# A change to a kernel

A Trainium2 kernel in Tile for eight cores. Each change is traced through the code before it is run; then its result is given, and at the end why.

## The inputs

From the reference program:

~~~python
kernel_name = 'mk_xattn_ffn_d1_seqx_r4_475a6a'
~~~

The reference program's inputs, by name, type and shape, before any split over the cores:

~~~text
x: bfloat16 [2, 512, 512]
ctx_2048: bfloat16 [2, 1024, 512]
L0_xattn_q_w: bfloat16 [512, 512]
L0_xattn_q_b: bfloat16 [512]
L0_xattn_k_w: bfloat16 [512, 512]
L0_xattn_k_b: bfloat16 [512]
L0_xattn_v_w: bfloat16 [512, 512]
L0_xattn_v_b: bfloat16 [512]
L0_xattn_k_img_w: bfloat16 [512, 512]
L0_xattn_k_img_b: bfloat16 [512]
L0_xattn_v_img_w: bfloat16 [512, 512]
L0_xattn_v_img_b: bfloat16 [512]
L0_xattn_o_w: bfloat16 [512, 512]
L0_xattn_o_b: bfloat16 [512]
L0_xattn_norm_q_w: bfloat16 [512]
L0_xattn_norm_k_w: bfloat16 [512]
L0_xattn_norm_k_img_w: bfloat16 [512]
L0_ffn_in_gamma: bfloat16 [512]
L0_ffn_in_beta: bfloat16 [512]
L0_ffn_agg_w: bfloat16 [512, 512]
L0_ffn_agg_b: bfloat16 [512]
L0_ffn_pn_gamma: bfloat16 [512]
L0_ffn_pn_beta: bfloat16 [512]
L0_ffn_d1_w: bfloat16 [512, 2048]
L0_ffn_d1_b: bfloat16 [2048]
L0_ffn_d2_w: bfloat16 [2048, 512]
L0_ffn_d2_b: bfloat16 [512]
L0_ffn_bc_w: bfloat16 [512, 512]
L0_ffn_bc_b: bfloat16 [512]
L0_ffn_gate_w: bfloat16 [512, 512]
L0_ffn_gate_b: bfloat16 [512]
L0_ffn_out_gamma: bfloat16 [512]
L0_ffn_out_beta: bfloat16 [512]
~~~

## The kernel

This version passes the check below. Parts that the changes do not touch are left out, as marked.

~~~python
import math
import concourse.bass as bass
from concourse import mybir
from concourse.masks import make_identity
BF = mybir.dt.bfloat16
F32 = mybir.dt.float32
AF = mybir.ActivationFunctionType
ALU = mybir.AluOpType
AX = mybir.AxisListType
A8 = ("core_a", "core_b", "hbm")
A4 = ("core_b", "hbm")
def input_shard_spec():
# ... lines 13 to 22 left out
ERF_P = [-2.72614225801306e-10, 2.77068142495902e-08, -2.10102402082508e-06, -5.69250639462346e-05,
         -7.34990630326855e-04, -2.95459980854025e-03, -1.60960333262415e-02]
ERF_Q = [0.0, 0.0, -1.45660718464996e-05, -2.13374055278905e-04, -1.68282697438203e-03, -7.37332916720468e-03,
         -1.42647390514189e-02]
def kernel(tc, ins, outs):
    nc = tc.nc
    V, S, G, T = nc.vector, nc.scalar, nc.gpsimd, nc.tensor
    out = outs[0]
    X = lambda n: ins["L0_xattn_" + n]
    Fn = lambda n: ins["L0_ffn_" + n]
    with tc.sbuf_pool(name="sb", bufs=1) as sb, tc.psum_pool(name="psc", bufs=2) as psc, \
            tc.psum_pool(name="poz", bufs=1) as poz, tc.psum_pool(name="pm", bufs=2) as pm, tc.manual_schedule():
        _n = [0]
# ... lines 36 to 51 stand in the diff
            wn = {}
            for n in ("k_img", "k", "q", "v_img", "v"):
                wn[n] = tl([128, 512], BF, "w" + n)
            vec = tl([45, 128], BF, "vec")
            row = lambda ap: ap.rearrange("(r f) -> r f", f=128)
            chunked = lambda ap: ap.rearrange("(t p) c -> p t c", p=128)
            one = lambda ap: ap.rearrange("(o f) -> o f", o=1)
# ... lines 59 to 105 stand in the diff
            D(out=gw[:], in_=chunked(Fn("gate_w")[:, :]))
            xres = tl([128, 512], BF, "xres")
            for b in range(2):
                D(out=xres[64 * b:64 * b + 64, :], in_=ins["x"][b, bass.ds(bS * 64, 64), :])
            og = tl([128, 512], BF, "og")
            D(out=og[:], in_=one(Fn("out_gamma")[:]).broadcast_to([128, 512]))
            ob = tl([128, 512], BF, "ob")
            D(out=ob[:], in_=one(Fn("out_beta")[:]).broadcast_to([128, 512]))
# ... lines 114 to 119 stand in the diff
            V.memset(onesm[:], 1.0)
            V.memset(onesm[0:1, :], 0.0)
            ind = tl([128, 4], F32, "ind")
            V.memset(ind[:], 0.0)
            for h in range(4):
                V.memset(ind[32 * h:32 * h + 32, h:h + 1], 1.0)
            eps = tl([128, 2], F32, "eps")
            V.memset(eps[:, 0:1], 1e-6)
            V.memset(eps[:, 1:2], 1e-5)
            mhalf = tl([128, 2], F32, "mhalf")
            V.memset(mhalf[:], -0.5)
            onef = tl([1, 128], F32, "onef")
            V.memset(onef[:], 1.0)
# ... lines 133 to 149 stand in the diff
            tb = [0]
            def tbank():
                tb[0] += 1
                k = tb[0] % 4
                if k == 1:
                    return poz.tile([128, 1024], BF, name="O")
                if k == 3:
                    return poz.tile([128, 1024], BF, name="Z")
                return bank(BF)
            cpy = {"v": V.tensor_copy, "s": S.copy}
            wT = {}
            def wtrans(n, e):
                ps = tbank()
                for c in range(4):
                    T.transpose(ps[:, 128 * c:128 * c + 128], wn[n][:, 128 * c:128 * c + 128], ident[:])
                wT[n] = tl([128, 4, 128], BF, "wT" + n)
                cpy[e](wT[n][:].rearrange("p a b -> p (a b)"), ps[:, 0:512])
            ctxT = tl([128, 4, 1024], BF, "ctxT")
            def ctrans(p):
                for half in range(2):
                    ps = tbank()
                    for ci in range(2):
                        for t in range(2):
                            c = 2 * half + ci
                            T.transpose(ps[:, 256 * ci + 128 * t:256 * ci + 128 * t + 128], ctx[:, 2 * p + t, 128 * c:128 * c + 128], ident[:])
                    cpy["vs"[half]](ctxT[:, 2 * half:2 * half + 2, 256 * p:256 * p + 256], ps[:, 0:512].rearrange("p (a b) -> p a b", a=2))
            kT = tl([128, 1024], BF, "kT")
            kq = tl([128, 1024], BF, "kq")
            xn = tl([128, 4, 512], BF, "xn")
# ... lines 179 to 182 left out
            xT = tl([128, 4, 512], BF, "xT")
            def xstats(t0):
                for t in (t0, t0 + 1):
                    V.bn_stats(bst[:, t], xs[:, t])
                for t in (t0, t0 + 1):
                    V.bn_aggr(mv[:, t], bst[:, t])
            def xnorm(t0):
                S.activation(lnt[:, t0:t0 + 2], mv[:, t0:t0 + 2, 1], AF.Ln, bias=eps[:, 1:2])
# ... lines 191 to 203 stand in the diff
                for t in range(4 * hf, 4 * hf + 4):
                    w = "v_img" if t < 2 else "v"
                    for c in range(4):
                        T.matmul(psV[hf][:, 128 * (t % 4):128 * (t % 4) + 128], ctxT[:, c, 128 * t:128 * t + 128], wT[w][:, c], start=c == 0, stop=c == 3)
            def xbn(t):
                V.bn_stats(bst[:, t], xs[:, t])
            def xag(t0):
                for t in (t0, t0 + 1):
                    V.bn_aggr(mv[:, t], bst[:, t])
                S.activation(lnt[:, t0:t0 + 2], mv[:, t0:t0 + 2, 1], AF.Ln, bias=eps[:, 1:2])
                S.activation(rx[:, t0:t0 + 2], lnt[:, t0:t0 + 2], AF.Exp, scale=-0.5)
            def xap(t):
                V.tensor_scalar(xn[:, t], xs[:, t], mv[:, t, 0:1], rx[:, t:t + 1], op0=ALU.subtract, op1=ALU.mult)
# ... lines 217 to 336 stand in the diff
            def scores(t, hp):
                ps = psc.tile([128, 1024], F32, name="sc")
                warm(ps, 1)
                for i in range(2):
                    T.matmul(ps[:, 512 * i:512 * i + 512], kT[:, 128 * t:128 * t + 128], (qmi if t < 2 else qm)[:, 2 * hp + i, :], start=True, stop=True)
                if t == 2:
                    for i in range(2):
                        T.matmul(ps[0:1, 512 * i:512 * i + 512], kT[:, 256:257], qmi[:, 2 * hp + i, :], start=True, stop=True)
                p = tl([128, 1024], BF, "P")
# ... lines 346 to 352 stand in the diff
                d = psO[a][zz]
                for h in range(4):
# ... lines 355 to 361 stand in the diff
                        l, rr = vv[:, t, hs], p
                    T.matmul(d[hs, :], l, rr, start=first, stop=last, tile_position=(0, 32 * h), skip_group_check=True)
            lazy = []
            def norm_img():
                o, z = psO[0]
# ... lines 367 to 371 left out
                def part(q):
                    c = slice(128 * q, 128 * q + 128)
                    V.reciprocal(zc_[:, c], zc_[:, c])
                    V.tensor_tensor(res[:, c], oc[:, c], zc_[:, c], op=ALU.mult)
                lazy.extend(lambda q=q: part(q) for q in range(4))
                aT[0] = res
            def norm(a):
                o, z = psO[a]
                lz = tl([128, 512], F32, "lz")
                S.activation(lz[:], z[:], AF.Ln)
                S.activation(lz[:], lz[:], AF.Exp, scale=-1.0)
                res = tl([128, 512], F32, "aT")
                V.tensor_tensor(res[:], o[:], lz[:], op=ALU.mult)
                aT[a] = res
# ... lines 386 to 395 stand in the diff
            def stat_mm(sq):
                ps = bank()
                T.matmul(ps[:, 0:16], onef[:], ep4[:], start=True, stop=False)
                T.matmul(ps[:, 0:16], sq2[:], sq[:].rearrange("p c k b -> p (c k b)"), start=False, stop=True)
                return ps
            def var_of(ps):
                m4 = tl([128, 4], F32, "m4")
                var = tl([128, 2], F32, "var")
                V.reduce_sum(m4[:], ps[:, 0:16].rearrange("p (c k) -> p k c", c=4), axis=AX.X)
                for b in range(2):
                    V.scalar_tensor_tensor(out=var[:, b:b + 1], in0=m4[:, b:b + 1], scalar=m4[:, b:b + 1], in1=m4[:, 2 + b:3 + b],
                                           op0=ALU.mult, op1=ALU.subtract, reverse1=True)
# ... lines 408 to 454 stand in the diff
                    for j in range(4):
                        T.matmul(ps[:, 2 * oc:2 * oc + 2], oT[:, j, 128 * oc:128 * oc + 128],
                                 r_al[:].rearrange("p (b j) o -> p j (b o)", j=4)[:, j, :], start=j == 0, stop=j == 3)
                sq = sqt[0]
                V.tensor_tensor(sq[:, :, 0, :], ps[:, 0:8].rearrange("p (c b) -> p c b", b=2), base[:], op=ALU.add)
                fin_stats(sq)
                yield 0.9
                ps = stat_mm(sq)
                m4, var = var_of(ps)
                w = tl([128, 2], F32, "w")
                V.tensor_scalar(w[:], var[:], 0.5 * (1 + 1e-6), 1e-11 - 1e-6 * (1 + 1e-6), op0=ALU.mult, op1=ALU.add)
                V.tensor_scalar(w[:], w[:], 1e-11, None, op0=ALU.max)
                r = tl([128, 2], F32, "r")
                G.tensor_tensor(r[:], w[:], mhalf[:], op=ALU.pow)
                m = tl([128, 2], F32, "m")
                V.tensor_scalar(m[:], m4[:, 0:2], rsq2, None, op0=ALU.mult)
                y = tl([128, 4, 2], F32, "y")
                V.tensor_tensor(y[:], sq[:, :, 0, :], bc8(m[:]), op=ALU.subtract)
# ... lines 473 to 490 left out
                sq = sqt[1]
                V.tensor_tensor(sq[:, :, 0, :], ps[:, 0:8].rearrange("p (c b) -> p c b", b=2), gcol(10), op=ALU.add)
                for s in range(4):
# ... lines 494 to 525 left out
                    rq = tl([128, 4], F32, "rq")
                    V.reciprocal(rq[:], pq[:, :, 1, 6])
                    u = tl([128, 4], F32, "u")
                    V.tensor_tensor(u[:], zc[:], pq[:, :, 0, 6], op=ALU.mult)
                    V.tensor_tensor(u[:], u[:], rq[:], op=ALU.mult)
                    gl = tl([128, 2, 2], BF, "gl")
                    V.scalar_tensor_tensor(out=gl[:].rearrange("p h b -> p (h b)"), in0=u[:], scalar=1.0, in1=zh[:], op0=ALU.add, op1=ALU.mult)
                    yield 3.4
                    ps = bank()
# ... lines 535 to 537 left out
                    o = tl([128, 8], F32, "po")
                    V.tensor_copy(o[:], ps[:, 0:8])
                    n = cc.remote_dma_broadcast_einops(nxt[:, 0:8, :], o[:], remote_sem=sems[2 + s], repeat="R p f -> S p R f")
                    for _ in range(min(1 + (s == 2), len(lazy))):
                        lazy.pop(0)()
                    yield 1.8
# ... lines 544 to 557 stand in the diff
                m = tl([128, 2], F32, "m")
                V.bn_aggr(m[:], st[:])
                r = tl([128, 1], F32, "r")
                V.tensor_scalar(r[:], m[:, 1:2], e, None, op0=ALU.add)
# ... lines 562 to 572 stand in the diff
                        pend.pop(0)()
                    if hp == 1:
                        if t < 2:
                            pend += [lambda t=t: av(t, 0, t == 0, False, 0), lambda t=t: av(t, 0, t == 0, False, 1)]
# ... lines 577 to 581 left out
                    yield 1.02
# ... lines 583 to 588 left out
                S.preload_act_table_set("sigmoid_and_others")
                V.tensor_tensor(aT[0][:], aT[0][:], aT[1][:], op=ALU.add)
                at = tl([128, 512], BF, "at")
                V.tensor_scalar(at[:], aT[0][:], vb[:], None, op0=ALU.add)
                n7 = cc.remote_dma_broadcast_einops(r_at[:], at[:].rearrange("p (s f) -> p s f", s=8), remote_sem=sems[6], rearrange="R p S f -> S p R f")
                x1 = psc.tile([128, 512], F32, name="sc")
                ep["x1"] = x1
                for b in range(2):
# ... lines 597 to 603 stand in the diff
                for j in range(4):
                    for b in range(2):
                        T.matmul(x1[64 * b:64 * b + 64, :], r_at[:, 4 * b + j, :], oT[:, j], start=False, stop=j == 3,
                                 tile_position=(0, 64 * b), skip_group_check=True)
                m, r = rowstats(x1[:], 1e-5)
                y = tl([128, 512], BF, "y")
                V.tensor_scalar(y[:], x1[:], m[:, 0:1], r[:], op0=ALU.subtract, op1=ALU.mult)
                ep["y"] = y
                yield 3.5
                ps = poz.tile([128, 1024], BF, name="O")
                for c in range(4):
                    T.transpose(ps[:, 128 * c:128 * c + 128], y[:, 128 * c:128 * c + 128], ident[:])
                yT = tl([128, 4, 128], BF, "yT")
# ... lines 617 to 628 stand in the diff
            while not (ea and eb):
                if not ea and (eb or ta <= tb_):
                    try:
                        ta += next(ga)
                    except StopIteration:
                        ea = True
                else:
                    try:
# ... lines 637 to 653 stand in the diff
            (nc.sync if b else S).dma_start(out=out[b].rearrange("(r p) f -> p r f", p=64), in_=r_fin[64 * b:64 * b + 64])
~~~

## The check

Each version is built for the chip and then run in the instruction-level simulator with its race detector on. The run must end, and the outputs must be finite and agree with the reference within bounds. A version can fail by a data race, a semaphore race, a deadlock, NaN or inf, wrong values, a read of memory that it has not written, or a refusal by the build. The simulator fills memory that was never written with NaN and refuses most reads of bytes that still belong to an earlier tile. Tile gives a tile its slot at its first write; tiles of one tag take their slots in the order in which the code first writes them, while other ready work may be reordered; a deadlock over slots is found when the kernel is built.

## Change 1, to the kernel above

~~~diff
--- before.py
+++ after.py
@@ -36,16 +36,17 @@
         def tl(shape, dt=F32, name=None):
             _n[0] += 1
             return sb.tile(shape, dt, name=(name or "t") + str(_n[0]))
-        r_ss = tl([128, 8, 12], F32, "r_ss")
+        r_ss = tl([128, 8, 10], F32, "r_ss")
+        r_sq = tl([128, 8, 4], F32, "r_sq")
         r_al = tl([128, 8, 1], BF, "r_al")
         rst9 = [tl([128, 9, 8], F32, "rst9") for _ in range(4)]
         r_at = tl([128, 8, 64], BF, "r_at")
         r_fin = tl([128, 8, 512], BF, "r_fin")
-        shared = [r_ss, r_al, r_at, r_fin]
+        shared = [r_ss, r_sq, r_al, r_at, r_fin]
         pm_i = [0]
         def bank(dt=F32):
             return pm.tile([128, 512 if dt == F32 else 1024], dt, name="m")
-        with tc.collective(replica_groups=[list(range(8))], shared_outs=[t[:] for t in shared] + [t[:, 0:8, :] for t in rst9], sems=8) as cc:
+        with tc.collective(replica_groups=[list(range(8))], shared_outs=[t[:] for t in shared] + [t[:, 0:8, :] for t in rst9], sems=9) as cc:
             sems = list(cc.sems)
             ctx = tl([128, 8, 512], BF, "ctx")
             csrc = ins["ctx_2048"][0].rearrange("(t p) c -> p t c", p=128)
@@ -59,47 +60,50 @@
             D = nc.sync.dma_start
             ident = tl([128, 128], BF, "ident")
             make_identity(nc, ident[:])
-            vecK = tl([5, 128], BF, "vecK")
-            vecA = tl([2, 128], BF, "vecA")
+            vecB = tl([2, 128], BF, "vecB")
+            vecX = tl([8, 128], BF, "vecX")
+            vecQ = tl([4, 128], BF, "vecQ")
+            vecV = tl([2, 128], BF, "vecV")
             xs = tl([128, 4, 512], BF, "xs")
-            qb = tl([128, 128], BF, "qb")
-            V.memset(qb[:], 0.0)
+            rows = tl([128, 4, 512], BF, "rows")
+            for i in range(4):
+                V.memset(rows[:, i], 0.0)
+            S.dma_start(out=wn["k_img"][:], in_=X("k_img_w")[:, :])
+            D(out=ctx[:, 0:2], in_=csrc[:, 0:2])
+            S.dma_start(out=wn["k"][:], in_=X("k_w")[:, :])
+            D(out=ctx[:, 2:4], in_=csrc[:, 2:4])
+            S.dma_start(out=ctx[:, 4:6], in_=csrc[:, 4:6])
+            D(out=ctx[:, 6:8], in_=csrc[:, 6:8])
+            S.preload_act_table_set("natural_log_exp_and_others")
+            for r, ap in enumerate((X("k_b"), X("k_img_b"))):
+                G.dma_start(out=vecB[r:r + 1, :], in_=row(ap[:]))
+            G.dma_start(out=vecX[:], in_=ins["x"][:, 511, :].rearrange("b (c f) -> b c f", f=128))
+            for r, ap in enumerate((X("q_b"), X("norm_q_w"), X("norm_k_w"), X("norm_k_img_w"))):
+                G.dma_start(out=vecQ[r:r + 1, :], in_=row(ap[:]))
+            for r, ap in enumerate((X("v_b"), X("v_img_b"))):
+                G.dma_start(out=vecV[r:r + 1, :], in_=row(ap[:]))
+            D(out=wn["q"][:], in_=X("q_w")[:, :])
             bS = nc.sync.partition_id()
             xsrc = ins["x"][bass.ds(bS // 4, 1)].rearrange("o (t p) c -> p (o t) c", p=128)
-            S.dma_start(out=wn["k_img"][:], in_=X("k_img_w")[:, :])
-            S.dma_start(out=ctx[:, 0:2], in_=csrc[:, 0:2])
             D(out=xs[:, 0:2], in_=xsrc[:, 0:2])
-            S.dma_start(out=wn["k"][:], in_=X("k_w")[:, :])
-            D(out=xs[:, 2:4], in_=xsrc[:, 2:4])
-            S.dma_start(out=ctx[:, 2:4], in_=csrc[:, 2:4])
-            S.preload_act_table_set("natural_log_exp_and_others")
-            G.dma_start(out=vecA[0:1, :], in_=row(X("k_b")[:]))
-            G.dma_start(out=vecA[1:2, :], in_=row(X("k_img_b")[:]))
-            D(out=ctx[:, 4:6], in_=csrc[:, 4:6])
-            D(out=ctx[:, 6:8], in_=csrc[:, 6:8])
-            D(out=wn["q"][:], in_=X("q_w")[:, :])
             D(out=wn["v_img"][:], in_=X("v_img_w")[:, :])
             D(out=wn["v"][:], in_=X("v_w")[:, :])
-            G.dma_start(out=qb[0:1, :], in_=one(X("q_b")[:]))
-            for r, ap in enumerate((X("norm_q_w"), X("norm_k_w"), X("norm_k_img_w"), X("v_b"), X("v_img_b"))):
-                G.dma_start(out=vecK[r:r + 1, :], in_=row(ap[:]))
+            D(out=xs[:, 2:4], in_=xsrc[:, 2:4])
             own = tl([128, 4, 512], BF, "own")
             D(out=own[:], in_=chunked(X("o_w")[:, :]))
             for r, ap in ((0, Fn("d1_b")), (2, Fn("in_gamma")), (6, Fn("in_beta")), (10, Fn("agg_b")), (14, Fn("pn_gamma")),
                           (18, Fn("pn_beta")), (22, Fn("d2_b")), (26, X("o_b"))):
                 k = ap.shape[0] // 128
                 D(out=vec[r:r + k, :], in_=row(ap[:]))
-            for b in range(2):
-                D(out=vec[30 + 4 * b:34 + 4 * b, :], in_=ins["x"][b, 511, :].rearrange("(c f) -> c f", f=128))
+            D(out=rows[0:1, 3, 0:128], in_=one(X("q_b")[:]))
             aggw = tl([128, 4, 512], BF, "aggw")
             D(out=aggw[:], in_=chunked(Fn("agg_w")[:, :]))
             d1 = tl([128, 4, 256], BF, "d1")
             D(out=d1[:], in_=chunked(Fn("d1_w")[:, :]))
             d2 = tl([128, 2, 512], BF, "d2")
             D(out=d2[:], in_=chunked(Fn("d2_w")[:, :]))
-            rows = tl([1, 3, 512], BF, "rows")
             for i, ap in enumerate((X("o_b"), Fn("bc_b"), Fn("gate_b"))):
-                D(out=rows[:, i], in_=one(ap[:]))
+                D(out=rows[0:1, i], in_=one(ap[:]))
             bcw = tl([128, 4, 512], BF, "bcw")
             D(out=bcw[:], in_=chunked(Fn("bc_w")[:, :]))
             gw = tl([128, 4, 512], BF, "gw")
@@ -114,6 +118,8 @@
             ones = tl([128, 512], BF, "ones")
             V.memset(ones[:], 1.0)
             bV = V.partition_id()
+            mat512 = tl([128, 128], F32, "mat512")
+            V.memset(mat512[:], 1.0 / 512.0)
             sq2 = tl([128, 128], F32, "sq2")
             V.memset(sq2[:], math.sqrt(2.0) / 512.0)
             onesm = tl([128, 128], BF, "onesm")
@@ -133,17 +139,19 @@
             ep4 = tl([1, 16], F32, "ep4")
             V.memset(ep4[:], 0.0)
             V.memset(ep4[0:1, 2:4], 2e-6)
+            msk = tl([128, 9, 4], BF, "msk")
+            V.memset(msk[:], 0.0)
+            V.memset(msk[:, 2, :], -1e30)
+            V.memset(msk[0:1, 2, :], 0.0)
+            V.memset(msk[0:1, 3, :], -1e30)
+            dm = tl([128, 8], BF, "dm")
+            V.memset(dm[:], 0.0)
+            vimp = tl([128, 128], BF, "vimp")
+            V.memset(vimp[:], 0.0)
+            rz = tl([128, 9], F32, "rz")
+            V.memset(rz[:], 1.0)
             sD0 = tl([128, 4, 2, 7], F32, "sD0")
-            V.memset(sD0[:], 0.0)
             sC = tl([128, 4, 2, 7], F32, "sC")
-            for i, v in enumerate(ERF_P):
-                V.memset(sC[:, :, 0, i:i + 1], v)
-            for i, v in enumerate(ERF_Q):
-                V.memset(sC[:, :, 1, i:i + 1], v)
-            sel = tl([2, 128], BF, "sel")
-            G.memset(sel[:], 1.0)
-            G.affine_select(out=sel[:], in_=sel[:], pattern=[[1, 128]], compare_op=ALU.is_ge, fill=0.0, base=0, channel_multiplier=-64)
-            G.affine_select(out=sel[:], in_=sel[:], pattern=[[-1, 128]], compare_op=ALU.is_ge, fill=0.0, base=63, channel_multiplier=64)
             wps = bank()
             for _ in range(6):
                 T.matmul(wps[:], ones[:, 0:128], ones[:], start=True, stop=True)
@@ -191,13 +199,10 @@
                 S.activation(rx[:, t0:t0 + 2], lnt[:, t0:t0 + 2], AF.Exp, scale=-0.5)
                 for t, e in ((t0, V), (t0 + 1, V)):
                     e.tensor_scalar(xn[:, t], xs[:, t], mv[:, t, 0:1], rx[:, t:t + 1], op0=ALU.subtract, op1=ALU.mult)
-            def kevac(pp, lo, hi, o, bi, sq=True):
+            def kevac(pp, lo, hi, o, bi):
                 n = hi - lo
-                V.tensor_scalar(kT[:, lo:hi], pp[:, o:o + n], colA[:, bi:bi + 1], None, op0=ALU.add)
-                if sq:
-                    S.activation(kq[:, lo:hi], kT[:, lo:hi], AF.Square)
+                V.tensor_scalar(kT[:, lo:hi], pp[:, o:o + n], colB[:, bi:bi + 1], None, op0=ALU.add)
             vv = tl([128, 8, 128], BF, "vv")
-            vim = tl([1, 128], BF, "vim")
             psV = []
             def vproj(hf):
                 psV.append(psc.tile([128, 512], F32, name="sc"))
@@ -217,120 +222,173 @@
             def warm(ps, k):
                 for _ in range(k):
                     T.matmul(ps[:, 0:256], ones[:, 0:128], ones[:, 0:256], start=True, stop=True)
+            ix = lambda t: t if t <= 2 else t + 1
             wtrans("k_img", "s")
-            xbn(0)
             ctrans(0)
             wtrans("k", "s")
-            xbn(1)
-            xag(0)
+            ctrans(1)
             wp = psc.tile([128, 1024], F32, name="sc")
-            for _ in range(5):
-                T.matmul(wp[:, 0:256], ones[:, 0:128], ones[:, 0:256], start=True, stop=True)
-            psv = tbank()
-            T.transpose(psv[:, 0:2], vecA[:], ident[0:2, 0:2])
-            colA = tl([128, 2], F32, "colA")
-            V.tensor_copy(colA[:], psv[:, 0:2])
-            xbn(2)
-            ctrans(1)
-            xbn(3)
-            xag(2)
+            warm(wp, 3)
             ctrans(2)
+            def tcol(v, n):
+                ps = tbank()
+                T.transpose(ps[:, 0:n], v[:], ident[0:n, 0:n])
+                col = tl([128, n], F32, "col")
+                V.tensor_copy(col[:], ps[:, 0:n])
+                return col
+            colB = tcol(vecB, 2)
+            ctrans(3)
             psA = psc.tile([128, 1024], F32, name="sc")
             for c in range(4):
                 T.matmul(psA[:, 0:257], wT["k_img"][:, c], ctxT[:, c, 0:257], start=c == 0, stop=c == 3)
-            kevac(psA, 0, 257, 0, 1, False)
+            kevac(psA, 0, 257, 0, 1)
             for c in range(4):
                 T.matmul(psA[:, 512:767], wT["k"][:, c], ctxT[:, c, 257:512], start=c == 0, stop=c == 3)
-            ctrans(3)
-            kevac(psA, 257, 512, 512, 0, False)
-            G.tensor_tensor(kq[:, 0:512], kT[:, 0:512], kT[:, 0:512], op=ALU.mult)
-            wtrans("q", "s")
-            wtrans("v_img", "s")
-            xap(0)
-            xap(1)
+            kevac(psA, 257, 512, 512, 0)
+            colX = tcol(vecX, 8)
+            xl = tl([128, 2, 4], F32, "xl")
+            V.tensor_copy(xl[:, 0], colX[:, bass.ds((bV // 4) * 4, 4)])
+            V.tensor_tensor(xl[:, 1], xl[:, 0], xl[:, 0], op=ALU.mult)
             psB = psc.tile([128, 512], F32, name="sc")
             for c in range(4):
                 T.matmul(psB[:], wT["k"][:, c], ctxT[:, c, 512:1024], start=c == 0, stop=c == 3)
+            psx = bank()
+            T.matmul(psx[:, 0:8], mat512[:], xl[:].rearrange("p a b -> p (a b)"), start=True, stop=True)
+            wtrans("q", "s")
+            S.activation(kq[:, 0:512], kT[:, 0:512], AF.Square)
+            lm = tl([128, 2], F32, "lm")
+            V.reduce_sum(lm[:], psx[:, 0:8].rearrange("p (k c) -> p k c", c=4), axis=AX.X)
+            lv = tl([128, 1], F32, "lv")
+            V.scalar_tensor_tensor(out=lv[:], in0=lm[:, 0:1], scalar=lm[:, 0:1], in1=lm[:, 1:2], op0=ALU.mult, op1=ALU.subtract, reverse1=True)
+            S.activation(lv[:], lv[:], AF.Ln, bias=eps[:, 1:2])
+            lr = tl([128, 1], F32, "lr")
+            S.activation(lr[:], lv[:], AF.Exp, scale=-0.5)
+            V.tensor_scalar(kT[:, 512:1024], psB[:], colB[:, 0:1], None, op0=ALU.add)
+            V.tensor_tensor(kq[:, 512:1024], kT[:, 512:1024], kT[:, 512:1024], op=ALU.mult)
+            xlb = tl([128, 4], BF, "xlb")
+            V.tensor_scalar(xlb[:], xl[:, 0], lm[:, 0:1], lr[:], op0=ALU.subtract, op1=ALU.mult)
+            wtrans("v_img", "s")
             wtrans("v", "s")
-            xap(2)
-            xap(3)
-            V.tensor_scalar(kT[:, 512:1024], psB[:], colA[:, 0:1], None, op0=ALU.add)
-            vproj(0)
-            S.activation(kq[:, 512:1024], kT[:, 512:1024], AF.Square)
+            colQ = tcol(vecQ, 4)
+            pql = bank()
             for c in range(4):
-                ps = tbank()
-                for t in range(4):
-                    T.transpose(ps[:, 128 * t:128 * t + 128], xn[:, t, 128 * c:128 * c + 128], ident[:])
-                cpy["vs"[c % 2]](xT[:, c], ps[:, 0:512])
-                if c == 1:
-                    S.copy(vv[:, 0:4].rearrange("p a b -> p (a b)"), psV[0][:])
-            vproj(1)
-            psm = bank()
-            for c in range(4):
-                T.matmul(psm[0:1, 0:128], ctxT[:, c, 256:257], wT["v_img"][:, c], start=c == 0, stop=c == 3)
-            V.tensor_copy(vim[:], psm[0:1, 0:128])
+                T.matmul(pql[:, 0:1], wT["q"][:, c], xlb[:, c:c + 1], start=c == 0, stop=c == 3)
+            ql = tl([128, 1], F32, "ql")
+            V.tensor_tensor(ql[:], pql[:, 0:1], colQ[:, 0:1], op=ALU.add)
+            qlq = tl([128, 1], BF, "qlq")
+            V.tensor_tensor(qlq[:], ql[:], ql[:], op=ALU.mult)
             pss = bank()
-            for t in range(8):
-                T.matmul(pss[:, t:t + 1], kq[:, 128 * t:128 * t + 128], ones[:, 0:1], start=True, stop=True)
-            ssl = tl([128, 12], F32, "ssl")
-            V.tensor_copy(ssl[:, 0:8], pss[:, 0:8])
-            V.tensor_copy(vv[:, 4:8].rearrange("p a b -> p (a b)"), psV[1][:])
-            psq = psc.tile([128, 1024], F32, name="sc")
-            pq_ = lambda t: psq[:, 512 * (t // 2) + 128 * (t % 2):512 * (t // 2) + 128 * (t % 2) + 128]
-            junk = tl([128, 512], BF, "junk")
             for t in range(4):
-                o = pq_(t)
-                T.matmul(o, ones[:, 0:128], qb[:], start=True, stop=False)
-                for c in range(4):
-                    T.matmul(o, xT[:, c, 128 * t:128 * t + 128], wT["q"][:, c], start=False, stop=c == 3)
-            for t in range(4):
-                S.activation(junk[:, 128 * t:128 * t + 128], pq_(t), AF.Square, accum_out=ssl[:, 8 + t:9 + t])
+                T.matmul(pss[:, ix(t):ix(t) + 1], kq[:, 128 * t:128 * t + 128], ones[:, 0:1], start=True, stop=True)
+            T.matmul(pss[:, 3:4], kq[:, 256:384], ones[:, 0:1], start=True, stop=True)
+            for t in range(4, 8):
+                T.matmul(pss[:, ix(t):ix(t) + 1], kq[:, 128 * t:128 * t + 128], ones[:, 0:1], start=True, stop=True)
+            T.matmul(pss[:, 9:10], ones[:, 0:128], qlq[:], start=True, stop=True)
+            ssl = tl([128, 10], F32, "ssl")
+            V.tensor_copy(ssl[:], pss[:, 0:10])
             n1 = cc.remote_dma_broadcast_einops(r_ss[:], ssl[:], remote_sem=sems[0], repeat="R p f -> S p R f")
-            psv = bank(BF)
-            T.transpose(psv[:, 0:5], vecK[:], ident[0:5, 0:5])
-            colK = tl([128, 5], F32, "colK")
-            V.tensor_copy(colK[:], psv[:, 0:5])
-            V.memset(vv[0:1, 2, :], 0.0)
             wqk = tl([128, 2], F32, "wqk")
             for i in range(2):
-                V.scalar_tensor_tensor(out=wqk[:, i:i + 1], in0=colK[:, 0:1], scalar=1.0 / math.sqrt(32.0), in1=colK[:, 1 + i:2 + i],
+                V.scalar_tensor_tensor(out=wqk[:, i:i + 1], in0=colQ[:, 1:2], scalar=1.0 / math.sqrt(32.0), in1=colQ[:, 2 + i:3 + i],
                                        op0=ALU.mult, op1=ALU.mult)
             indw = tl([128, 2, 4], F32, "indw")
             for i in range(2):
                 V.tensor_scalar(indw[:, i], ind[:], wqk[:, i:i + 1], None, op0=ALU.mult)
             qbd = tl([128, 4], BF, "qbd")
             qbi = tl([128, 4], BF, "qbi")
-            vb = tl([128, 1], F32, "vb")
-            V.tensor_tensor(vb[:], colK[:, 3:4], colK[:, 4:5], op=ALU.add)
-            oT = tl([128, 4, 512], BF, "oT")
-            for c in range(4):
-                ps = tbank()
-                for t in range(4):
-                    T.transpose(ps[:, 128 * t:128 * t + 128], own[:, t, 128 * c:128 * c + 128], ident[:])
-                cpy["vs"[c % 2]](oT[:, c], ps[:, 0:512])
-            warm(psc.tile([128, 1024], F32, name="sc"), 12)
-            cc.wait_inc(sems[0], n1, acquire=[r_ss[:]])
-            sst = tl([128, 12], F32, "sst")
-            V.reduce_sum(sst[:], r_ss[:, bass.ds((bV // 4) * 4, 4), :].rearrange("p r t -> p t r"), axis=AX.X)
-            rl = tl([128, 12], F32, "rl")
-            rs = tl([128, 12], F32, "rs")
-            S.activation(rl[:], sst[:], AF.Ln, scale=1.0 / 512.0, bias=eps[:, 0:1])
-            S.activation(rs[:], rl[:], AF.Exp, scale=-0.5)
-            qs = tl([128, 4, 128], BF, "qs")
-            V.tensor_tensor(qs[:].rearrange("p (a t) d -> p a t d", a=2), psq[:].rearrange("p (a t d) -> p a t d", a=2, d=128)[:, :, 0:2, :],
-                            rs[:, 8:12].rearrange("p (a t) -> p a t", a=2).unsqueeze(3).broadcast_to([128, 2, 2, 128]), op=ALU.mult)
-            psT = tbank()
-            warm(poz.tile([128, 512], F32, name="O"), 6)
-            for t in range(4):
-                T.transpose(psT[:, 128 * t:128 * t + 128], qs[:, t], ident[:])
+            V.tensor_scalar(qbd[:], indw[:, 0], ql[:], None, op0=ALU.mult)
+            V.tensor_scalar(qbi[:], indw[:, 1], ql[:], None, op0=ALU.mult)
+            rs = tl([128, 10], F32, "rs")
             qT = tl([128, 512], BF, "qT")
-            V.tensor_copy(qT[:], psT[:, 0:512])
             qm = tl([128, 4, 512], BF, "qm")
             qmi = tl([128, 4, 512], BF, "qmi")
-            V.tensor_scalar(qbd[:], indw[:, 0], qT[:, 511:512], None, op0=ALU.mult)
-            V.tensor_scalar(qbi[:], indw[:, 1], qT[:, 511:512], None, op0=ALU.mult)
-            for h in range(4):
-                V.tensor_scalar(qm[:, h], qT[:], indw[:, 0, h:h + 1], None, op0=ALU.mult)
+            oT = tl([128, 4, 512], BF, "oT")
+            vb = tl([128, 1], F32, "vb")
+            vbb = tl([128, 1], BF, "vbb")
+            cols = tl([128, 45], F32, "cols")
+            tb2 = [0]
+            def obank():
+                tb2[0] += 1
+                return poz.tile([128, 1024], BF, name="OZ"[tb2[0] % 2])
+            def consts():
+                V.memset(sD0[:], 0.0)
+                for i, v in enumerate(ERF_P):
+                    V.memset(sC[:, :, 0, i:i + 1], v)
+                for i, v in enumerate(ERF_Q):
+                    V.memset(sC[:, :, 1, i:i + 1], v)
+            def queries():
+                ps = obank()
+                T.transpose(ps[:, 0:2], vecV[:], ident[0:2, 0:2])
+                colV = tl([128, 2], F32, "colV")
+                V.tensor_copy(colV[:], ps[:, 0:2])
+                V.tensor_tensor(vb[:], colV[:, 0:1], colV[:, 1:2], op=ALU.add)
+                V.tensor_copy(vbb[:], vb[:])
+                xbn(0)
+                xbn(1)
+                yield 0.8
+                vproj(0)
+                S.copy(vv[:, 0:4].rearrange("p a b -> p (a b)"), psV[0][:])
+                yield 1.2
+                V.memset(vv[0:1, 2, :], 0.0)
+                ps = poz.tile([128, 512], F32, name="O")
+                for c in range(4):
+                    T.matmul(ps[0:1, 0:128], ctxT[:, c, 256:257], wT["v_img"][:, c], start=c == 0, stop=c == 3)
+                V.tensor_copy(vimp[0:1, :], ps[0:1, 0:128])
+                vproj(1)
+                S.copy(vv[:, 4:8].rearrange("p a b -> p (a b)"), psV[1][:])
+                yield 1.8
+                for c in range(4):
+                    ps = obank()
+                    for t in range(4):
+                        T.transpose(ps[:, 128 * t:128 * t + 128], own[:, t, 128 * c:128 * c + 128], ident[:])
+                    cpy["vs"[c % 2]](oT[:, c], ps[:, 0:512])
+                yield 1.2
+                xag(0)
+                xap(0)
+                xap(1)
+                yield 1.2
+                xbn(2)
+                xbn(3)
+                xag(2)
+                xap(2)
+                xap(3)
+                yield 2.0
+                for c in range(4):
+                    ps = obank()
+                    for t in range(4):
+                        T.transpose(ps[:, 128 * t:128 * t + 128], xn[:, t, 128 * c:128 * c + 128], ident[:])
+                    cpy["vs"[c % 2]](xT[:, c], ps[:, 0:512])
+                yield 1.4
+                psq = psc.tile([128, 1024], F32, name="sc")
+                pq_ = lambda t: psq[:, 512 * (t // 2) + 128 * (t % 2):512 * (t // 2) + 128 * (t % 2) + 128]
+                junk = tl([128, 512], BF, "junk")
+                ssq = tl([128, 4], F32, "ssq")
+                for t in range(4):
+                    o = pq_(t)
+                    T.matmul(o, ones[:, 0:128], rows[:, 3, 0:128], start=True, stop=False)
+                    for c in range(4):
+                        T.matmul(o, xT[:, c, 128 * t:128 * t + 128], wT["q"][:, c], start=False, stop=c == 3)
+                for t in range(4):
+                    S.activation(junk[:, 128 * t:128 * t + 128], pq_(t), AF.Square, accum_out=ssq[:, t:t + 1])
+                nq = cc.remote_dma_broadcast_einops(r_sq[:], ssq[:], remote_sem=sems[8], repeat="R p f -> S p R f")
+                yield 1.6
+                cc.wait_inc(sems[8], nq, acquire=[r_sq[:]])
+                sst = tl([128, 4], F32, "sst")
+                V.reduce_sum(sst[:], r_sq[:, bass.ds((bV // 4) * 4, 4), :].rearrange("p r t -> p t r"), axis=AX.X)
+                rl = tl([128, 4], F32, "rl")
+                rq = tl([128, 4], F32, "rq")
+                S.activation(rl[:], sst[:], AF.Ln, scale=1.0 / 512.0, bias=eps[:, 0:1])
+                S.activation(rq[:], rl[:], AF.Exp, scale=-0.5)
+                qs = tl([128, 4, 128], BF, "qs")
+                V.tensor_tensor(qs[:].rearrange("p (a t) d -> p a t d", a=2), psq[:].rearrange("p (a t d) -> p a t d", a=2, d=128)[:, :, 0:2, :],
+                                rq[:].rearrange("p (a t) -> p a t", a=2).unsqueeze(3).broadcast_to([128, 2, 2, 128]), op=ALU.mult)
+                ps = obank()
+                for t in range(4):
+                    T.transpose(ps[:, 128 * t:128 * t + 128], qs[:, t], ident[:])
+                V.tensor_copy(qT[:], ps[:, 0:512])
+                for h in range(4):
+                    V.tensor_scalar(qmi[:, h], qT[:], indw[:, 1, h:h + 1], None, op0=ALU.mult)
+                yield 2.4
             psO = {}
             aT = {}
             P = {}
@@ -346,7 +404,7 @@
                 P[t, hp] = p
                 return ps, p
             def expo(t, ps, p):
-                S.activation(p[:], ps[:], AF.Exp, scale=rs[:, t:t + 1])
+                S.activation(p[:], ps[:], AF.Exp, scale=rs[:, ix(t):ix(t) + 1])
             def av(t, a, first, last, zz):
                 if first and zz == 0:
                     psO[a] = (poz.tile([128, 512], F32, name="O"), poz.tile([128, 512], F32, name="Z"))
@@ -355,7 +413,7 @@
                     p = P[t, h // 2][:, 512 * (h % 2):512 * (h % 2) + 512]
                     hs = slice(32 * h, 32 * h + 32)
                     if t == 2 and a == 0:
-                        l, rr = (ones[0:1, 0:32] if zz else vim[0:1, hs]), p[0:1, :]
+                        l, rr = (ones[0:1, 0:32] if zz else vimp[0:1, hs]), p[0:1, :]
                     elif zz:
                         l, rr = (onesm if t == 2 else ones)[:, 0:32], p
                     else:
@@ -386,10 +444,9 @@
             bc8 = lambda a: a.unsqueeze(1).broadcast_to([128, 4, 2])
             gcol = lambda i: cols[:, i:i + 4].unsqueeze(2).broadcast_to([128, 4, 2])
             sqt = [tl([128, 4, 2, 2], F32, "sqt") for _ in range(2)]
-            cols = tl([128, 45], F32, "cols")
             cs = tl([128, 2], F32, "cs")
             b1 = tl([128, 2], F32, "b1")
-            bcs = tl([2, 512], BF, "bcs")
+            ep = {}
             rsq2 = math.sqrt(0.5)
             def fin_stats(sq, e_mm=True):
                 V.scalar_tensor_tensor(out=sq[:, :, 1, :], in0=sq[:, :, 0, :], scalar=math.sqrt(2.0), in1=sq[:, :, 0, :], op0=ALU.mult, op1=ALU.mult)
@@ -408,47 +465,66 @@
                 return m4, var
             def chain():
                 psl = bank()
+                po = lambda i: psl[:, 4 * i:4 * i + 4]
+                T.matmul(psl[:, 0:36], ident[:], msk[:].rearrange("p a b -> p (a b)"), start=True, stop=False)
+                for t in range(2):
+                    T.matmul(po(t), kT[:, 128 * t:128 * t + 128], qbi[:], start=False, stop=False)
+                T.matmul(psl[0:1, 8:12], kT[:, 256:257], qbi[:], start=False, stop=False)
                 for t in range(2, 8):
-                    T.matmul(psl[:, 4 * t:4 * t + 4], kT[:, 128 * t:128 * t + 128], qbd[:], start=True, stop=True)
-                for t in range(2):
-                    T.matmul(psl[:, 4 * t:4 * t + 4], kT[:, 128 * t:128 * t + 128], qbi[:], start=True, stop=True)
-                T.matmul(psl[0:1, 8:12], kT[:, 256:257], qbi[:], start=True, stop=True)
-                sl = tl([128, 8, 4], F32, "sl")
-                V.tensor_tensor(sl[:], psl[:, 0:32].rearrange("p (t h) -> p t h", h=4), rs[:, 0:8].unsqueeze(2).broadcast_to([128, 8, 4]), op=ALU.mult)
-                pl = tl([128, 8, 4], BF, "pl")
+                    T.matmul(po(t + 1), kT[:, 128 * t:128 * t + 128], qbd[:], start=False, stop=t == 7)
+                yield 1.2
+                cc.wait_inc(sems[0], n1, acquire=[r_ss[:]])
+                sst = tl([128, 10], F32, "sst")
+                V.reduce_sum(sst[:], r_ss[:, bass.ds((bV // 4) * 4, 4), :].rearrange("p r t -> p t r"), axis=AX.X)
+                rl = tl([128, 10], F32, "rl")
+                S.activation(rl[:], sst[:], AF.Ln, scale=1.0 / 512.0, bias=eps[:, 0:1])
+                S.activation(rs[:], rl[:], AF.Exp, scale=-0.5)
+                sl = tl([128, 9, 4], F32, "sl")
+                V.scalar_tensor_tensor(out=sl[:], in0=psl[:, 0:36].rearrange("p (t h) -> p t h", h=4), scalar=rs[:, 9:10],
+                                       in1=rs[:, 0:9].unsqueeze(2).broadcast_to([128, 9, 4]), op0=ALU.mult, op1=ALU.mult)
+                mx = tl([128, 8], BF, "mx")
+                for a, sli in enumerate((slice(0, 3), slice(3, 9))):
+                    V.reduce_max(mx[:, 4 * a:4 * a + 4], sl[:, sli].rearrange("p t h -> p h t"), axis=AX.X)
+                yield 1.3
+                psT = bank(BF)
+                T.transpose(psT[0:8, 0:128], mx[:], ident[:])
+                m8 = tl([8, 1], F32, "m8")
+                V.reduce_max(m8[:], psT[0:8, 0:128], axis=AX.X)
+                V.tensor_scalar(dm[0:8, :], ident[0:8, 0:8], m8[:], None, op0=ALU.mult)
+                yield 0.8
+                psM = bank()
+                T.matmul(psM[:, 0:8], ones[:, 0:128], dm[:], start=True, stop=True)
+                for a, sli in enumerate((slice(0, 3), slice(3, 9))):
+                    V.tensor_tensor(sl[:, sli], sl[:, sli], psM[:, 4 * a:4 * a + 4].unsqueeze(1).broadcast_to([128, 3 + 3 * a, 4]), op=ALU.subtract)
+                pl = tl([128, 9, 4], BF, "pl")
                 S.activation(pl[:], sl[:], AF.Exp)
-                for h in range(4):
-                    V.tensor_scalar(qmi[:, h], qT[:], indw[:, 1, h:h + 1], None, op0=ALU.mult)
-                yield 1.25
+                yield 1.0
                 psa = bank()
-                seqs = {0: [(0, 0), (1, 0), (2, 1)], 1: [(2, 2), (3, 0), (4, 0), (5, 0), (6, 0), (7, 0)]}
                 for z in (1, 0):
-                    for a in range(2):
-                        ts = seqs[a]
-                        for i, (t, m) in enumerate(ts):
-                            st, sp = i == 0, i == len(ts) - 1
-                            o = psa[:, 8 * z + 4 * a:8 * z + 4 * a + 4]
-                            if m == 1:
-                                T.matmul(o, ones[0:1, 0:128] if z else vim[:], pl[0:1, t, :], start=st, stop=sp)
-                            else:
-                                T.matmul(o, (onesm[:] if m == 2 else ones[:, 0:128]) if z else vv[:, t, :], pl[:, t, :], start=st, stop=sp)
-                rz = tl([128, 2, 4], F32, "rz")
-                rzf = rz[:].rearrange("p a h -> p (a h)")
-                V.reciprocal(rzf, psa[:, 8:16])
-                V.tensor_tensor(rz[:], rz[:], ind[:].unsqueeze(1).broadcast_to([128, 2, 4]), op=ALU.mult)
-                V.tensor_tensor(rzf, psa[:, 0:8], rzf, op=ALU.mult)
+                    for a, sl_ in enumerate((range(3), range(3, 9))):
+                        o = psa[:, 16 * z + 4 * a:16 * z + 4 * a + 4]
+                        for i in sl_:
+                            l = ones[:, 0:128] if z else vimp[:] if i == 2 else vv[:, i if i < 2 else i - 1]
+                            T.matmul(o, l, pl[:, i, :], start=i == sl_[0], stop=i == sl_[-1])
+                T.matmul(psa[:, 8:9], ident[:], vbb[:], start=True, stop=True)
+                rzf = rz[:, 0:8]
+                V.reciprocal(rzf, psa[:, 16:24])
+                rz3 = rzf.rearrange("p (a h) -> p a h", h=4)
+                V.tensor_tensor(rz3, rz3, ind[:].unsqueeze(1).broadcast_to([128, 2, 4]), op=ALU.mult)
+                alj = tl([128, 9], F32, "alj")
                 al0 = tl([128, 1], F32, "al0")
-                V.reduce_sum(al0[:], rzf, axis=AX.X)
+                V.scalar_tensor_tensor(out=alj[:], in0=psa[:, 0:9], scalar=1.0, in1=rz[:], op0=ALU.mult, op1=ALU.mult, accum_out=al0[:])
                 al = tl([128, 1], BF, "al")
-                V.tensor_tensor(al[:], al0[:], vb[:], op=ALU.add)
+                V.tensor_copy(al[:], al0[:])
                 n2 = cc.remote_dma_broadcast_einops(r_al[:], al[:], remote_sem=sems[1], repeat="R p f -> S p R f")
                 yield 0.3
                 psv = bank(BF)
-                T.transpose(psv[:, 0:38], vec[0:38, :], ident[0:38, 0:38])
-                V.tensor_copy(cols[:, 0:38], psv[:, 0:38])
+                T.transpose(psv[:, 0:30], vec[0:30, :], ident[0:30, 0:30])
+                V.tensor_copy(cols[:, 0:30], psv[:, 0:30])
                 base = tl([128, 4, 2], F32, "base")
-                V.tensor_tensor(base[:], cols[:, 30:38].rearrange("p (b c) -> p c b", c=4), gcol(26), op=ALU.add)
-                yield 2.6
+                V.tensor_tensor(base[:], colX[:].rearrange("p (b c) -> p c b", c=4), gcol(26), op=ALU.add)
+                consts()
+                yield 1.0
                 cc.wait_inc(sems[1], n2, acquire=[r_al[:]])
                 ps = bank()
                 for oc in range(4):
@@ -544,14 +620,9 @@
                     cc.wait_inc(sems[2 + s], n, acquire=[nxt[:]])
                     sq = sqt[s % 2]
                     V.reduce_sum(sq[:, :, 0, :], nxt[:].rearrange("p r (c b) -> p c b r", b=2), axis=AX.X)
-                thb = tl([128, 4, 2], BF, "thb")
-                V.tensor_copy(thb[:], sq[:, :, 0, :])
-                yield 0.4
-                ps = bank()
-                T.matmul(ps[0:2, :], ones[0:1, 0:2], rows[:, 1], start=True, stop=False)
-                for c in range(4):
-                    T.matmul(ps[0:2, :], thb[:, c, :], bcw[:, c], start=False, stop=c == 3)
-                V.tensor_copy(bcs[:], ps[0:2, :])
+                thB = tl([128, 4, 2, 64], BF, "thB")
+                V.tensor_copy(thB[:], sq[:, :, 0, :].unsqueeze(3).broadcast_to([128, 4, 2, 64]))
+                ep["thB"] = thB
             def rowstats(src, e):
                 st = tl([128, 6], F32, "st")
                 V.bn_stats(st[:], src)
@@ -562,11 +633,14 @@
                 r2 = tl([128, 1], F32, "r")
                 G.tensor_tensor(r2[:], r[:], mhalf[:, 0:1], op=ALU.pow)
                 return m, r2
-            ep = {}
             def bulk():
+                yield from queries()
                 units = [(t, hp) for t in range(8) for hp in range(2)]
                 pend = []
                 for (t, hp) in units:
+                    if t == 0:
+                        for h in (2 * hp, 2 * hp + 1):
+                            V.tensor_scalar(qm[:, h], qT[:], indw[:, 0, h:h + 1], None, op0=ALU.mult)
                     ps, p = scores(t, hp)
                     expo(t, ps, p)
                     if pend:
@@ -597,7 +671,7 @@
                     T.matmul(x1[64 * b:64 * b + 64, :], ident[:, 64 * b:64 * b + 64], xres[:], start=True, stop=False,
                              tile_position=(0, 64 * b), skip_group_check=True)
                 for b in range(2):
-                    T.matmul(x1[64 * b:64 * b + 64, :], ones[0:1, 0:64], rows[:, 0], start=False, stop=False,
+                    T.matmul(x1[64 * b:64 * b + 64, :], ones[:, 0:64], rows[:, 0], start=False, stop=False,
                              tile_position=(0, 64 * b), skip_group_check=True)
                 yield 3.5
                 cc.wait_inc(sems[6], n7, acquire=[r_at[:]])
@@ -617,12 +691,19 @@
                 S.copy(yT[:].rearrange("p a b -> p (a b)"), ps[:, 0:512])
                 yield 1.0
                 pg = poz.tile([128, 512], F32, name="Z")
-                T.matmul(pg[:], ones[0:1, 0:128], rows[:, 2], start=True, stop=False)
+                T.matmul(pg[:], ones[:, 0:128], rows[:, 2], start=True, stop=False)
                 for c in range(4):
                     T.matmul(pg[:], yT[:, c], gw[:, c], start=False, stop=c == 3)
                 gt = tl([128, 512], F32, "gt")
                 S.activation(gt[:], pg[:], AF.Sigmoid)
                 ep["gt"] = gt
+                xb = tl([128, 512], F32, "xb")
+                V.tensor_tensor(xb[:], x1[:], ob[:], op=ALU.add)
+                ep["xb"] = xb
+                pb = psc.tile([128, 1024], F32, name="sc")
+                for hf in range(2):
+                    T.matmul(pb[:, 512 * hf:512 * hf + 256], ones[:, 0:128], rows[:, 1, 256 * hf:256 * hf + 256], start=True, stop=False)
+                ep["pb"] = pb
             ga, gb_ = chain(), bulk()
             ta, tb_ = 0.0, 0.6
             ea = eb = False
@@ -637,17 +718,26 @@
                         tb_ += next(gb_)
                     except StopIteration:
                         eb = True
-            x1, y, gt = ep["x1"], ep["y"], ep["gt"]
-            pb = psc.tile([128, 512], F32, name="sc")
-            T.matmul(pb[:], sel[:], bcs[:], start=True, stop=True)
-            V.tensor_tensor(gt[:], gt[:], pb[:], op=ALU.mult)
-            V.tensor_tensor(gt[:], gt[:], y[:], op=ALU.add)
-            m, r = rowstats(gt[:], 1e-6)
-            V.tensor_scalar(gt[:], gt[:], m[:, 0:1], r[:], op0=ALU.subtract, op1=ALU.mult)
-            V.tensor_tensor(gt[:], gt[:], og[:], op=ALU.mult)
-            V.tensor_tensor(gt[:], gt[:], ob[:], op=ALU.add)
+            y, gt, xb, pb, thB = ep["y"], ep["gt"], ep["xb"], ep["pb"], ep["thB"]
+            st = tl([128, 2, 6], F32, "st")
+            for hf in range(2):
+                cs_ = slice(256 * hf, 256 * hf + 256)
+                for c in range(4):
+                    T.matmul(pb[:, 512 * hf:512 * hf + 256], thB[:, c].rearrange("p b t -> p (b t)"), bcw[:, c, cs_], start=False, stop=c == 3)
+            for hf in range(2):
+                cs_ = slice(256 * hf, 256 * hf + 256)
+                V.tensor_tensor(gt[:, cs_], gt[:, cs_], pb[:, 512 * hf:512 * hf + 256], op=ALU.mult)
+                V.tensor_tensor(gt[:, cs_], gt[:, cs_], y[:, cs_], op=ALU.add)
+                V.bn_stats(st[:, hf], gt[:, cs_])
+            m = tl([128, 2], F32, "m")
+            V.bn_aggr(m[:], st[:])
+            r = tl([128, 1], F32, "r")
+            V.tensor_scalar(r[:], m[:, 1:2], 1e-6, None, op0=ALU.add)
+            r2 = tl([128, 1], F32, "r")
+            G.tensor_tensor(r2[:], r[:], mhalf[:, 0:1], op=ALU.pow)
+            V.scalar_tensor_tensor(out=gt[:], in0=gt[:], scalar=m[:, 0:1], in1=og[:], op0=ALU.subtract, op1=ALU.mult)
             fin = tl([128, 512], BF, "fin")
-            V.tensor_tensor(fin[:], gt[:], x1[:], op=ALU.add)
+            V.scalar_tensor_tensor(out=fin[:], in0=gt[:], scalar=r2[:], in1=xb[:], op0=ALU.mult, op1=ALU.add)
             n8 = cc.remote_dma_broadcast_einops(r_fin[:], fin[:], remote_sem=sems[7], repeat="R p f -> S p R f")
             cc.wait_inc(sems[7], n8, acquire=[r_fin[:]])
         for b in range(2):
~~~

### Trace

1. Hunks in order.
 - Shared tiles: `r_ss` goes from 12 to 10 columns; a new `r_sq` [128,8,4]; `sems=9`.
 - Loads: `vecB/vecX/vecQ/vecV` replace `vecA/vecK/qb`; `rows` becomes [128,4,512], zeroed.
 - Constants: `mat512`, `msk`, `dm`, `vimp`, `rz`; the `sD0/sC` memsets move into `consts()`; `sel` goes.
 - Projection: the last query row gets its own LN and q path (`xl`, `psx`, `pql`, `ql`). The full query path moves to generator `queries()`, with PSUM tags O, Z and sc.
 - `expo` uses `ix(t)`; `av` uses `vimp`.
 - `chain`: masked 9-block logits in one bank `psl`, an explicit maximum, `psa` columns 0:9 and 16:24.
 - `thB` replaces `thb/bcs`; `pb` and `xb` are made in `bulk`; the tail is refused into two halves.

2. Semaphores. `n1` still goes on `sems[0]`, and `nq` alone uses `sems[8]`, index 8 of 9. Steps 2+s reach 5, and 6 and 7 belong to `n7`, `n8`. No other transfer uses `sems[0]` or `sems[8]`, so no increment from another transfer can satisfy either wait.

3. Generator interleaving, with `ta=0`, `tb_=0.6`. Chain 1: ta 1.2. Bulk 1 (`vbb`, `xbn`): tb 1.4. Chain 2 (wait `sems[0]`, `rs`, `mx`): 2.5. Bulk 2 (`vproj(0)`): 2.6. Chain 3: 3.3. Bulk 3 (`vimp`, `vproj(1)`): 4.4. Chain 4 (`pl`): 4.3. Chain 5 then runs, since 4.3 <= 4.4, and reads `vv[:, 0..7]`, `vimp`, `vbb`: all written by bulk 1 to 3. ta 4.6. Bulk 4 writes `oT`: 5.6. Chain 6 (`cols`, `consts()`): 5.6. Chain 7 reads `oT` after `sems[1]`, and bulk 4 came before it whichever way the tie at 5.6 falls. The order is fixed at build time.

4. Can the cores wait on each other? `n1` is sent before either generator starts. `n2` needs only `n1`'s data and local work. `nq` comes in a later bulk section and needs local `psq`; a core may first wait on `sems[1]`, but each peer's `n2` precedes its own `nq`. No cycle.

5. PSUM slots. "sc" holds up to 1024 F32, two banks, times 2; O and Z one each; "m" two: eight banks.
 - `wp`, `psA`, `psB` in sequence: `psA`'s last read is `kevac(psA, 257, ...)`, before `psB`.
 - `psx` stays live across `wtrans("q")`, one tbank at most from "m"; two slots cover it.
 - `psl` is live across chain's first yield; the printed `queries` takes `obank` and `psc`, never `bank`. Later `psT`, `psM`, `psa` have at most one predecessor live.
 - `psq` is held until `qs`; `scores` starts only after `yield from queries()`.
 - At the end `x1` and `pb` need at most both sc slots, and no printed later line takes a third. The left-out lines 583 to 588 lie before `x1`.

6. The O and Z tags. `obank` alternates from Z; each tile is copied out before the next of its tag. The F32 `ps` named O for `vimp` is read by `V.tensor_copy(vimp[0:1, :], ...)` before the next O. No held slot.

7. `psl` accumulation. `T.matmul(psl[:, 0:36], ident[:], msk..., start=True, stop=False)` sets all 36 columns; every later write has `start=False`. By the Trainium skill's PSUM page, a matmul without the first flag adds where the bit is set, so scores add onto the mask. `psl[0:1, 8:12]` names one partition; its bits are already set. The final `stop=t == 7` lies on columns 32:36 only; the skill says that flag has no observable effect on the chip. Whether the check wants a stop per subregion cannot be settled here.

8. `psa`. Groups close one after another, with `start=i == sl_[0]`, before the next opens, so bit clearing by a later group does no harm: the data stay. Column 8 is `ident @ vbb`. `alj` reads columns 0:9, all written; `rz[:, 8]` is 1.0 from the memset.

9. Masks. Index 2 is the image key 256 at partition 0, others -1e30; index 3 is text block 2 with partition 0 masked. After `rs` factors, at most 1e3 each with eps 1e-6, -1e30 stays within fp32. Group 0 is 0..2, group 1 is 3..8; every group has unmasked entries. The exponential of about -1e30 is 0. `vimp` rows 1 to 127 are zero by memset, so index 2 contributes partition 0 only.
 The maximum rounds through bf16, yet the same value is subtracted in numerator and denominator, so it cancels.

10. `ssl` columns: `ix` gives 0,1,2,4 for t 0..3 and 5..8 for t 4..7; column 3 repeats `kq[:, 256:384]`; 9 is the query sum. All ten are written before the copy. `expo` with `ix(2)=2` gives block 2's factor, the same sums as column 3.

11. Last-row LN. `mat512` averages `xl` and its square; `lm` holds mean and mean square; `reverse1` gives `lm1 - lm0^2`. `colX` columns are b*4+c, and `(bV // 4) * 4` selects the own batch. `ql` adds `colQ[:, 0]`, which is `q_b`; `indw` takes columns 1, 2, 3 in load order. `chain` multiplies by `rs[:, 9:10]`. Values agree with the old normalised column 511.

12. Is the load `vecX[:]` from `rearrange("b (c f) -> b c f")` legal? The destination is [8,128], the source [2,4,128]: 1024 elements each, in the same order. The skill's partition rule concerns the SBUF side, whose dim 0 is the 8 partitions. The different rank may be refused by a shape check; the printed lines do not show one. It stays open as a build risk, as does `V.reduce_max(mx...)` into bf16, which rounds but sums nothing.

13. Unwritten bytes. `rows` is zeroed on 128 partitions, then row 0 is loaded, slots 0 to 3; `vec` rows 0 to 29 are filled (26+4) and only 0:30 transposed. `base` now reads `colX`. `sD0/sC` are filled in chain 6, before chain's printed later stages. `qm` heads are written at t = 0 by both hp; its first read is at t = 2.

14. Tail. `thB[:, c]` gives output row b*64+t. `pb` halves sit in columns 0:256 and 512:768, two banks, so the two open groups cannot clear each other's bits. `bn_aggr` merges two 256-wide halves. `(gt - m)*og*r2 + (x1 + ob)` equals the old expression. Each V instruction has one PSUM tensor: `x1`, `pb`, `psl` or `psa`; G touches only SBUF.

15. Weighing. No certain fault was found. The riskiest new access is chain 5's read of `vv`, `vimp` and `vbb`, closed by bulk 3 running before it, at 3.3 against 2.6. What remains is the builder's view of the `vecX` rank, and the open `psl` subregions; a refusal of the rank would come first. Forecast: pass.

Verdict before the run: it passes the check (chance of passing: 74 in 100).

### Result

The version passed the check.

## Why change 1 passed

A near version read memory that it had not written, or went out of bounds:

~~~text
concourse.bass_interp.WorkerFailure: Worker process crashed during simulation: 1 (exit code 1), 2 (exit code 1), 3 (exit code 1), 4 (exit code 1), 5 (exit code 1), 6 (exit code 1), 7 (exit code 1), 8 (exit code 1)
Worker 1 raised RuntimeError: Attempt to read data for sbuf tensor oT76_395 (id: 81) accessed memory that's uninitialized
(The other workers' errors are in this exception's `raised`, and on stderr.)
~~~

From that version to this one (the hunks that bear on the fault; 11 others are left out):

~~~diff
--- before.py
+++ after.py
@@ -312,13 +324,10 @@
                 V.tensor_tensor(vb[:], colV[:, 0:1], colV[:, 1:2], op=ALU.add)
                 V.tensor_copy(vbb[:], vb[:])
-                for n in ("v_img", "v"):
-                    ps = obank()
-                    for c in range(4):
-                        T.transpose(ps[:, 128 * c:128 * c + 128], wn[n][:, 128 * c:128 * c + 128], ident[:])
-                    wT[n] = tl([128, 4, 128], BF, "wT" + n)
-                    S.copy(wT[n][:].rearrange("p a b -> p (a b)"), ps[:, 0:512])
                 xbn(0)
+                xbn(1)
+                yield 0.8
                 vproj(0)
                 S.copy(vv[:, 0:4].rearrange("p a b -> p (a b)"), psV[0][:])
+                yield 1.2
                 V.memset(vv[0:1, 2, :], 0.0)
                 ps = poz.tile([128, 512], F32, name="O")
@@ -326,9 +335,13 @@
                     T.matmul(ps[0:1, 0:128], ctxT[:, c, 256:257], wT["v_img"][:, c], start=c == 0, stop=c == 3)
                 V.tensor_copy(vimp[0:1, :], ps[0:1, 0:128])
-                yield 1.6
                 vproj(1)
                 S.copy(vv[:, 4:8].rearrange("p a b -> p (a b)"), psV[1][:])
-                yield 1.6
-                xbn(1)
+                yield 1.8
+                for c in range(4):
+                    ps = obank()
+                    for t in range(4):
+                        T.transpose(ps[:, 128 * t:128 * t + 128], own[:, t, 128 * c:128 * c + 128], ident[:])
+                    cpy["vs"[c % 2]](oT[:, c], ps[:, 0:512])
+                yield 1.2
                 xag(0)
                 xap(0)
@@ -360,10 +373,4 @@
                 nq = cc.remote_dma_broadcast_einops(r_sq[:], ssq[:], remote_sem=sems[8], repeat="R p f -> S p R f")
                 yield 1.6
-                for c in range(4):
-                    ps = obank()
-                    for t in range(4):
-                        T.transpose(ps[:, 128 * t:128 * t + 128], own[:, t, 128 * c:128 * c + 128], ident[:])
-                    cpy["vs"[c % 2]](oT[:, c], ps[:, 0:512])
-                yield 1.2
                 cc.wait_inc(sems[8], nq, acquire=[r_sq[:]])
                 sst = tl([128, 4], F32, "sst")
~~~

The place most easily broken is the order in which `chain()` and `queries()` are interleaved while the program is built. The loop alternates them by the amounts yielded, so whichever segment is emitted first comes first in the code. A read emitted before its buffer's write has no earlier write to wait for.

`chain` first reads `oT[:, j, 128 * oc:128 * oc + 128]` in its seventh segment, once the counter stands at 1.2 + 1.3 + 0.8 + 1.0 + 0.3 + 1.0 = 5.6. Here `cpy["vs"[c % 2]](oT[:, c], ps[:, 0:512])` stands in the fourth segment of `queries()`. Bulk reaches 0.6 + 0.8 + 1.2 + 1.8 = 4.4 before that segment, which runs once the chain is at 4.6, ahead of its seventh.

In the near version the same block stood after `nq` and `yield 1.6`, in bulk's seventh segment. Its counter went 2.2, 3.8, 5.0, 7.0, 8.4, 10.0. With the chain's yields as printed here, the chain, at 5.6, was chosen once bulk stood at 7.0, so the `oT` matmul was emitted three bulk segments early. The message names exactly `oT76_395` as uninitialized; of the printed readers only that matmul can come before the write, since `bulk` reads `oT` after its own generator has written it.

The order rule comes from the loop in the code; the refusal comes from the message.

On a chip. No chip run of this version is shown, and a pass in the simulator leaves that open.

The trace in hindsight. Step 3 decided it: its counters recount correctly, and it puts bulk 4, which writes `oT`, before chain 7, which reads it, whatever the tie at 5.6 gives.

Step 14 is false in "Each V instruction has one PSUM tensor: `x1`, `pb`, `psl` or `psa`". VectorE also reads `psM`, `psx`, `pql`, `pss` and `psq` in the changed code; each of those instructions still has one PSUM tensor input.

Step 15 ranked chain 5's `vv` read riskiest; the near run broke on `oT`. The pass settles step 12's `vecX` shapes and bf16 maximum, and step 7's stop flags, for the build and simulator only. Step 5 rested partly on left-out lines.

To carry over. When generators are interleaved by yielded costs, add up both counters and check that each buffer's writing segment is emitted before its first reading segment, especially when a block moves to another segment or yields change.
